# A change to a kernel

A Trainium2 kernel in raw Bass. Each change is traced through the code before it is run; then its result is given, and at the end why.

## The inputs

From the reference program:

~~~python
kernel_name = 'mk_xattn_ffn_d1_seqx_r4_1ec210'
~~~

The reference program's inputs, by name, type and shape:

~~~text
x: float32 [4, 512, 512]
ctx_512: float32 [4, 1601, 128]
L0_xattn_Wq: float32 [2048, 512]
L0_xattn_w_kc_q: float32 [16, 128, 384]
L0_xattn_w_kc_kv: float32 [16, 128, 128]
L0_xattn_W_qr: float32 [16, 384, 64]
L0_xattn_W_kr: float32 [16, 128, 64]
L0_xattn_Wo: float32 [512, 2048]
L0_ffn_router_w: float32 [512, 8]
L0_ffn_router_b: float32 [8]
L0_ffn_expert_w: float32 [8, 512, 512]
L0_ffn_expert_b: float32 [8, 512]
L0_ffn_proj_w: float32 [512, 512]
L0_ffn_proj_b: float32 [512]
L0_ffn_norm_w: float32 [512]
~~~

## The kernel

This version passes the check below. Parts that the changes do not touch are left out, as marked.

~~~python
from contextlib import ExitStack
import numpy as np
import concourse.bass as bass
from concourse import mybir
F32 = mybir.dt.float32
F32R = mybir.dt.float32r
U32 = mybir.dt.uint32
ACT = mybir.ActivationFunctionType
ALU = mybir.AluOpType
AX = mybir.AxisListType
P = 128
B, S, D = 4, 512, 512
L, C = 1601, 128
H, K, CQ, R = 16, 128, 384, 64
E = 8
LT = (L + P - 1) // P
LR = L - (LT - 1) * P
ST = S // P
KD = D // P
QT = CQ // P
CH = 402
CHUNKS = [(c * CH, min(CH, L + 1 - c * CH), min(CH, L - c * CH)) for c in range(4)]
GROUPS = [range(4 * g, min(4 * g + 4, LT)) for g in range(4)]
HW = S // 2
NT = B * ST
# ... lines 26 to 32 stand in the diff
    def __init__(self, h, n, p, fold, stored=None, next_batch=None):
        self.h, self.n, self.p, self.fold, self.stored, self.next_batch = h, n, p, fold, stored, next_batch
    def has(self, d):
        return self.h is None or 0 <= self.h + d < H
def heads_of(eng, b, step, first=True, last=True):
    n0 = b * H
    for h in (0, 1):
        step(Place(h, n0 + h, h % 2, first, stored=None if first else b))
    with eng.Fori(1, H // 2 - 1) as i:
        for p in (0, 1):
            step(Place(None, n0 + i * 2 + p, p, first))
    for h in range(H - 2, H + 1):
        step(Place(h, n0 + h, h % 2, first, next_batch=None if last else b + 1))
def batches(eng, step):
    step(0, True, False)
    with eng.Fori(1, B - 1) as b:
        step(b, False, False)
    step(B - 1, False, True)
def build(nc, x, kv, w_first, w_fold, w_score, router_w, router_b, expert_w, expert_b, proj_w,
          proj_b, norm_w, rope_q, rope_k, iota, out):
    with ExitStack() as ctx:
        sem = lambda name: ctx.enter_context(nc.semaphore(name))
        x1_dram = nc.dram_tensor("x1_scratch", (P, NT, D), F32).ap()
        fold_g = nc.dram_tensor("g_scratch", (H, P, CQ), F32).ap()
        fold_o = nc.dram_tensor("wo_scratch", (H, P, D), F32).ap()
        x1_stored = sem("x1_stored")
        with ExitStack() as mem:
            early = {name: mem.enter_context(nc.sbuf_tensor("early_" + name, shape, F32))
                     for name, shape in EARLY.items()}
        everyone = lambda v: v.rearrange("(a n) -> a n", a=1).broadcast_to([P, v.shape[0]])
# ... lines 63 to 81 stand in the diff
        kv_in = shared.enter_context(nc.sbuf_tensor("kv_in", [P, LT, C], F32))
    xnT = pair("xnT", [P, KD, S])
    wq = pair("wq", [P, D])
    wr = pair("wr", [P, 2 * CQ])
    qk = pair("qk", [P, S])
    qr = pair("qr", [P, QT, S])
    x_next = sb("x_next", [P, ST, D])
    trig_k = sb("trig_k", [P, 2, LT, C // 2])
    cos_q = sb("cos_q", [P, QT, S])
    sin_q = sb("sin_q", [P, QT, S])
    straight = sb("straight", [P, QT, S])
    turned_q = sb("turned_q", [P, QT, S])
    with ExitStack() as shared:
        fold_in = shared.enter_context(nc.sbuf_tensor("fold_in", [P, C + D], F32))
        score_in = shared.enter_context(nc.sbuf_tensor("score_in", [R, CQ + C], F32))
    xn = [sb(f"xn{p}", [P, D]) for p in (0, 1)]
    sb("fold_rest", [P, C + D + CQ + C - 2 * D])
    wq_in = sb("wq_in", [P, D])
    wr_in = sb("wr_in", [P, 2 * CQ])
    kvT = pair("kvT", [P, LT * P])
    kvl = pair("kvl", [P, LT, C])
    wo = pair("wo", [P, D])
    qc = [pair(f"qc{p}", [P, S]) for p in (0, 1)]
    ctxT = pair("ctxT", [P, S])
    e32 = [sb(f"e32_{p}", [P, L + 1]) for p in (0, 1)]
    x1 = sb("x1", [P, ST, D])
    wo_in = sb("wo_in", [P, D])
    ident = sb("ident", [P, P])
# ... lines 110 to 116 stand in the diff
    var = sb("var", [P, ST])
    std = sb("std", [P, ST])
    rstd = sb("rstd", [P, ST])
# ... lines 120 to 122 left out
    eT = [pair(f"eT{f}", [P, LT, HW]) for f in (0, 1)]
    psum = lambda name, shape: mem.enter_context(nc.psum_tensor(name, shape, F32))
# ... lines 125 to 128 left out
    tables_in, kv_loaded, x_in = sem("tables_in"), sem("kv_loaded"), sem("x_in")
    rotary_in = sem("rotary_in")
    score_loaded, fold_loaded = sem("score_loaded"), sem("fold_loaded")
    made_g, made_o, copied_g, copied_o = sem("made_g"), sem("made_o"), sem("copied_g"), sem("copied_o")
    g_stored, o_stored = sem("g_stored"), sem("o_stored")
    wq_loaded, wr_loaded, wo_loaded = sem("wq_loaded"), sem("wr_loaded"), sem("wo_loaded")
    ident_zero, ident_ready, pad_ready = sem("ident_zero"), sem("ident_ready"), sem("pad_ready")
    stat_made, var_ready, eps_added, std_ready, rstd_ready, xn_ready = (sem("stat_made"), sem("var_ready"),
        sem("eps_added"), sem("std_ready"), sem("rstd_ready"), sem("xn_ready"))
    kv_mult, kv_roped, kv_hi, kv_lo = sem("kv_mult"), sem("kv_roped"), sem("kv_hi"), sem("kv_lo")
    pro_turned, pro_hi, pro_lo = sem("pro_turned"), sem("pro_hi"), sem("pro_lo")
# ... lines 140 to 146 stand in the diff
    qb_ready, rope_mult, rope_sum = sem("qb_ready"), sem("rope_mult"), sem("rope_sum")
    rope_hi, rope_lo = sem("rope_hi"), sem("rope_lo")
    qc_ready, qc_hi, qc_lo = sem("qc_ready"), sem("qc_hi"), sem("qc_lo")
    op_ready, op_done = sem("op_ready"), sem("op_done")
    f32 = lambda ap: ap.bitcast(F32)
    with nc.Block() as block:
        @block.sync
        def _(sp):
            one = lambda t, h: t[bass.ds(h, 1)].rearrange("a p n -> (a p) n")
            def load_inputs(b, first):
                if not first:
                    sp.wait_ge(op_done, b * 64 - 60)
                sp.dma_start(x_next[:], x[bass.ds(b, 1)].rearrange("a (t p) d -> p (a t) d", p=P)).then_inc(x_in, 16)
# ... lines 160 to 162 left out
                kv_b = kv[bass.ds(b, 1)]
                sp.dma_start(kv_in[:, 0:LT - 1, :], kv_b[:, 0:(LT - 1) * P].rearrange("a (t p) c -> p (a t) c", p=P)).then_inc(kv_loaded, 16)
                sp.dma_start(kv_in[0:LR, LT - 1, :], kv_b[:, (LT - 1) * P:L].rearrange("a p c -> (a p) c")).then_inc(kv_loaded, 16)
            def load_weights(b, first, last):
                if first:
                    return load_and_fold()
                def load_query(h, free):
                    sp.wait_ge(wq_lo, free)
                    sp.dma_start(wq_in[:], one(w_first, h)[:, 0:D]).then_inc(wq_loaded, 16)
                def load_rotary(h, free):
                    sp.wait_ge(wr_lo, free)
                    sp.dma_start(wr_in[:, 0:CQ], one(w_first, h)[:, D:WQ]).then_inc(wr_loaded, 16)
                    sp.dma_start(wr_in[:, CQ:2 * CQ], one(fold_g, h)).then_inc(wr_loaded, 16)
                def load_out(h, free):
                    sp.wait_ge(wo_lo, free)
                    sp.dma_start(wo_in[:], one(fold_o, h)).then_inc(wo_loaded, 16)
# ... lines 179 to 199 left out
            def load_and_fold():
                def load_query(h):
                    sp.wait_ge(wq_lo, h)
                    sp.dma_start(wq_in[:], one(w_first, h)[:, 0:D]).then_inc(wq_loaded, 16)
                def load_rotary(h):
                    sp.wait_ge(wr_lo, h)
                    sp.dma_start(wr_in[:, 0:CQ], one(w_first, h)[:, D:WQ]).then_inc(wr_loaded, 16)
                def load_score(h):
                    sp.wait_ge(made_g, h)
                    sp.dma_start(score_in[:], one(w_score, h)).then_inc(score_loaded, 16)
                def load_fold(h):
                    sp.wait_ge(made_o, h)
                    sp.dma_start(fold_in[:], one(w_fold, h)).then_inc(fold_loaded, 16)
                def store_g(h):
                    sp.wait_ge(copied_g, h + 1)
                    sp.dma_start(one(fold_g, h), wr_in[:, CQ:2 * CQ]).then_inc(g_stored, 16)
                def store_o(h):
                    sp.wait_ge(copied_o, h + 1)
                    sp.dma_start(one(fold_o, h), wo_in[:]).then_inc(o_stored, 16)
                def place(n, has):
# ... lines 220 to 228 left out
                sp.dma_start(wq_in[:], one(w_first, 0)[:, 0:D]).then_inc(wq_loaded, 16)
                sp.dma_start(wr_in[:, 0:CQ], one(w_first, 0)[:, D:WQ]).then_inc(wr_loaded, 16)
                sp.wait_ge(pro_turned, 4)
                sp.dma_start(score_in[:], one(w_score, 0)).then_inc(score_loaded, 16)
                sp.dma_start(fold_in[:], one(w_fold, 0)).then_inc(fold_loaded, 16)
# ... lines 234 to 241 left out
                place(0, at(0))
                with sp.Fori(1, H - 3) as n:
                    place(n, lambda d: True)
                for h in range(H - 3, H):
                    place(h, at(h))
                load_inputs(1, False)
                store_o(H - 1)
            load_inputs(0, True)
            sp.dma_start(cos_q[:], rope_q[0]).then_inc(tables_in, 16)
# ... lines 251 to 258 stand in the diff
            pool.wait_ge(ident_zero, 1)
            nc.gpsimd.affine_select(out=ident[:], in_=ident[:], compare_op=ALU.not_equal, fill=1.0, base=0,
                                    pattern=[[-1, P]], channel_multiplier=1).then_inc(ident_ready, 1)
            def low(out, full, high):
                return nc.gpsimd.tensor_tensor(out, full, f32(high), ALU.subtract)
            def first_low(n):
                pool.wait_ge(wq_hi, n + 1)
                low(wq[1][:], wq_in[:], wq[0][:]).then_inc(wq_lo, 1)
            def rotary_low(n):
                pool.wait_ge(wr_hi, n + 1)
                low(wr[1][:], wr_in[:], wr[0][:]).then_inc(wr_lo, 1)
            def rope(n, m):
                pool.wait_ge(rope_mult, n * 3 + max(2, m + 1))
                nc.gpsimd.tensor_tensor(straight[:, m, :], straight[:, m, :], turned_q[:, m, :], ALU.add).then_inc(rope_sum, 1)
            def rope_low(n, m):
                pool.wait_ge(rope_hi, n * 3 + (m + 1))
                low(qr[1][:, m, :], straight[:, m, :], qr[0][:, m, :]).then_inc(rope_lo, 1)
            def head(at):
# ... lines 277 to 279 left out
                if at.has(-1):
                    pool.wait_ge(wo_hi, n)
                    low(wo[1][:], wo_in[:], wo[0][:]).then_inc(wo_lo, 1)
# ... lines 283 to 301 left out
        def _(pe):
            def split_product(out, w, xx, first, last):
# ... lines 304 to 317 stand in the diff
                    pe.wait_ge(qa_lo, n + 1)
                else:
# ... lines 320 to 322 left out
            def chain_c(n):
                pe.wait_ge(rope_mult, n * 3 + 3)
                for m in range(QT):
# ... lines 326 to 328 left out
                    mm = split_product(item_bank[:], w, [t[:, m, :] for t in qr], m == 0, m == QT - 1)
                mm.then_inc(qc_ready, 1)
            def scores(at, t, c):
# ... lines 332 to 334 left out
                if t > 0 or at.h != 0:
                    pe.wait_ge(exp_done, at.n * 16 + (4 * t + c - 3))
                q = [w[:, t * P:(t + 1) * P] for w in qc[at.p]]
                split_product(score_bank[:, c, 0:width], q, [k[:, lo:lo + width] for k in kvT], True, True).then_inc(scores_ready, 1)
            def turn(n, h, t, g, added=None):
                if g < 3:
                    last_key = min((GROUPS[g][-1] + 1) * P, L)
                    pe.wait_ge(exp_done, n * 16 + (4 * t + -(-last_key // CH)))
# ... lines 343 to 346 left out
                for i, lt in enumerate(GROUPS[g]):
                    rows = min(P, L - lt * P)
                    mm = nc.tensor.transpose(turn_bank[g % 2][0:rows, i, :], e32[t % 2][:, lt * P:lt * P + rows], ident[:])
                mm.then_inc(e_turned, 1)
            def fold_score(n, bank):
                pe.wait_ge(score_loaded, n * 16 + 16)
                for m in range(QT):
                    mm = nc.tensor.matmul(bank[:, m * P:(m + 1) * P], score_in[:, m * P:(m + 1) * P],
                                          score_in[:, CQ:CQ + C], start=True, stop=True)
                mm.then_inc(made_g, 1)
# ... lines 357 to 361 left out
            def context(n, half, part, first=False):
# ... lines 363 to 368 left out
                for lt in range(LT):
                    rows = min(P, L - lt * P)
                    mm = nc.tensor.matmul(out, kvl[kp][0:rows, lt, :], eT[half][ep][0:rows, lt, :],
                                          start=(part == 0 and lt == 0), stop=(part == 2 and lt == LT - 1))
                if part == 2:
                    mm.then_inc(pv_done, 1)
# ... lines 375 to 388 left out
            def outputs_before(n, t, bank, any_before):
                before, heads = (t - 1, 1) if t > 0 else (ST - 1, 2)
                those = [j for j in range(ST) if OUT_STAGE[j] == before and j % 2 == bank]
                return n * 4 + (those[-1] + 1 - heads * 4) if those and any_before else None
            def head(at):
                n = at.n
                for t in range(ST):
                    for c in range(4):
# ... lines 397 to 404 left out
                        if t == 0 and at.has(-1):
                            turn(n - 1, None, ST - 1, c, outputs_before(n, 0, c, at.has(-2)))
                    if t == 0:
                        if at.has(-1):
                            context(n - 1, 0, 2)
# ... lines 410 to 416 stand in the diff
                        if at.has(2) and at.fold:
                            pe.wait_ge(e_lo, n * 16 + 3)
# ... lines 419 to 442 left out
            def turn_inputs(b, first, g):
# ... lines 444 to 447 left out
                if g < 4:
                    pe.wait_ge(xn_ready, b * 4 + (g + 1))
                    for k in range(KD):
                        mm = nc.tensor.transpose(turn_bank[g % 2][:, k, :], xn[g % 2][:, k * P:(k + 1) * P], ident[:])
                else:
                    if g == 4:
                        pe.wait_ge(kv_roped, b * 2 + 2)
                    for i, lt in enumerate(GROUPS[g - 4]):
                        mm = nc.tensor.transpose(turn_bank[g % 2][:, i, :], kv_r[:, lt, :], ident[:])
                mm.then_inc(pro_turned, 1)
            def batch(b, first, last):
                n0 = b * H
# ... lines 460 to 466 stand in the diff
                for m in range(QT):
                    chain_b(n0, m)
# ... lines 469 to 478 left out
        def _(act):
            def hi(out, in_):
                return nc.scalar.activation(out, in_, ACT.Copy)
            def chain_hi(n, m):
                act.wait_ge(rope_sum, n * 3 + (m + 1))
                hi(qr[0][:, m, :], straight[:, m, :]).then_inc(rope_hi, 1)
            def turn_hi(n, h, t, g):
# ... lines 486 to 490 left out
                hi(eT[half][0][0:rows, 4 * g:4 * g + k, (t % 2) * P:(t % 2 + 1) * P], turn_bank[g % 2][0:rows, 0:k, :]).then_inc(e_hi, 1)
            def query_weights_hi(n, first=False):
                act.wait_ge(wq_loaded, n * 16 + 16)
                if not first:
                    act.wait_ge(qa_ready, n)
                hi(wq[0][:], wq_in[:]).then_inc(wq_hi, 1)
            def rotary_weights_hi(n, fold, first=False):
# ... lines 498 to 504 left out
                hi(wr[0][:], wr_in[:]).then_inc(wr_hi, 1)
            def context_hi(n, half):
                act.wait_ge(pv_done, n * 2 + (half + 1))
                cols = slice(half * HW, (half + 1) * HW)
                hi(ctxT[0][:, cols], ctx_bank[:, cols]).then_inc(ctx_hi, 1)
            def head(at):
                n = at.n
                for t in range(ST):
# ... lines 513 to 530 left out
                    if t == 3 and at.has(1):
                        act.wait_ge(qc_ready, n + 2)
                        hi(qc[1 - at.p][0][:], item_bank[:]).then_inc(qc_hi, 1)
                    if at.has(0):
                        act.wait_ge(nmax_ready, n * 4 + (t + 1))
                        for c, (lo, _, width) in enumerate(CHUNKS):
                            nc.scalar.activation(e32[t % 2][:, lo:lo + width], score_bank[:, c, 0:width], ACT.Exp,
                                                 bias=nmax[:, at.p, t:t + 1],
                                                 accum_out=sums[:, at.p, t, c:c + 1]).then_inc(exp_done, 1)
                    if t == 0 and at.has(1):
                        act.wait_ge(qa_ready, n + 2)
                        hi(qk[0][:], item_bank[:]).then_inc(qa_hi, 1)
                    if t == 1 and at.has(-1):
# ... lines 544 to 549 left out
                        hi(wo[0][:], wo_in[:]).then_inc(wo_hi, 1)
# ... lines 551 to 555 left out
            def inputs_hi(b, g):
                act.wait_ge(pro_turned, b * 8 + (g + 1))
                if g < 4:
                    hi(xnT[0][:, :, g * P:(g + 1) * P], turn_bank[g % 2][:]).then_inc(pro_hi, 1)
                else:
                    k = len(GROUPS[g - 4])
                    lo = GROUPS[g - 4][0] * P
                    hi(kvT[0][:, lo:lo + k * P], turn_bank[g % 2][:, 0:k, :].rearrange("p k c -> p (k c)")).then_inc(pro_hi, 1)
            def batch(b, first, last):
# ... lines 565 to 568 left out
                if not first:
                    act.wait_ge(op_done, n0 * 4)
                    act.dma_start(x1_dram[:, bass.ds(b * ST - ST, ST), :], x1[:]).then_inc(x1_stored, 16)
# ... lines 572 to 574 left out
                act.wait_ge(qa_ready, n0 + 1)
                hi(qk[0][:], item_bank[:]).then_inc(qa_hi, 1)
# ... lines 577 to 586 left out
                hi(kvl[0][:], kv_r[:]).then_inc(kv_hi, 1)
                act.wait_ge(qc_ready, n0 + 1)
                hi(qc[0][0][:], item_bank[:]).then_inc(qc_hi, 1)
# ... lines 590 to 594 left out
            act.dma_start(x1_dram[:, B * ST - ST:B * ST, :], x1[:]).then_inc(x1_stored, 16)
        @block.vector
        def _(dve):
            def low(out, full, high):
                return nc.vector.tensor_tensor(out, full, f32(high), ALU.subtract)
            def chain_rope(n, m, first=False):
# ... lines 601 to 603 left out
                nc.vector.tensor_tensor(straight[:, m, :], item_bank[:], cos_q[:, m, :], ALU.mult)
                if m < 2:
                    nc.vector.tensor_tensor(turned_q[:, 1 - m, :], item_bank[:], sin_q[:, m, :], ALU.mult).then_inc(rope_mult, 1)
                else:
                    nc.vector.tensor_tensor(turned_q[64:P, m, :], item_bank[0:64, :], sin_q[0:64, m, :], ALU.mult)
                    nc.vector.tensor_tensor(turned_q[0:64, m, :], item_bank[64:P, :], sin_q[64:P, m, :], ALU.mult).then_inc(rope_mult, 1)
            def turn_lo(n, t, g):
                dve.wait_ge(e_hi, n * 16 + (4 * t + g + 1))
                half, k = t // 2, len(GROUPS[g])
                rows = P if g < 3 else LR
# ... lines 614 to 624 stand in the diff
                    dve.wait_ge(wr_lo, n)
                    dve.wait_ge(g_stored, n * 16)
                nc.vector.tensor_copy(wr_in[:, CQ:2 * CQ], bank[:, 0:CQ]).then_inc(copied_g, 1)
# ... lines 628 to 633 left out
            def context_lo(n, half):
                dve.wait_ge(ctx_hi, n * 2 + (half + 1))
                cols = slice(half * HW, (half + 1) * HW)
                low(ctxT[1][:, cols], ctx_bank[:, cols], ctxT[0][:, cols]).then_inc(ctx_lo, 1)
            def add_output(n, p, j, first):
                dve.wait_ge(op_ready, n * 4 + (j + 1))
                if not first:
                    dve.wait_ge(op_done, n * 4 + (j - 3))
                out = turn_bank[j % 2][:].rearrange("p k c -> p (k c)")
                so_far = x_next if first else x1
                nc.vector.scalar_tensor_tensor(x1[:, j, :], out, recip[:, p, j:j + 1], so_far[:, j, :],
                                               ALU.mult, ALU.add).then_inc(op_done, 1)
            def norm_stats(b):
                dve.wait_ge(x_in, b * 16 + 16)
                for t in range(ST):
                    nc.vector.bn_stats(stats[:, t, :], x_next[:, t, :]).then_inc(stat_made, 1)
                dve.wait_ge(stat_made, b * 4 + 4)
                nc.vector.memset(rsum[:], 0.0)
                for t in range(ST):
                    nc.vector.bn_aggr(mv[:, t, :], stats[:, t, :]).then_inc(var_ready, 1)
                dve.wait_ge(var_ready, b * 4 + 4)
                nc.vector.tensor_scalar(var[:], mv[:, :, 1], LN_EPS, None, ALU.add).then_inc(eps_added, 1)
            def norm(b, t):
                if t == 0:
                    dve.wait_ge(std_ready, b + 1)
                    nc.vector.reciprocal(rstd[:], std[:]).then_inc(rstd_ready, 1)
# ... lines 660 to 662 left out
                nc.vector.tensor_scalar(xn[t % 2][:], x_next[:, t, :], mv[:, t, 0:1], rstd[:, t:t + 1],
                                        ALU.subtract, ALU.mult).then_inc(xn_ready, 1)
            two = lambda ap: ap.rearrange("p t (f two) -> p t f two", two=2)
            hc, fc = C // 2, C // 4
            def trig(which, lo, hi):
                return trig_k[:, which, :, lo:hi].rearrange("p t (f o) -> p t f o", o=1).broadcast_to([P, LT, hi - lo, 2])
            def rope_keys_products(b, first):
# ... lines 670 to 672 left out
                nc.vector.tensor_tensor(two(kv_t[:, :, 0:hc]), two(kv_in[:, :, hc:C]), trig(1, 0, fc), ALU.mult).then_inc(kv_mult, 1)
                nc.vector.tensor_tensor(two(kv_t[:, :, hc:C]), two(kv_in[:, :, 0:hc]), trig(1, fc, hc), ALU.mult).then_inc(kv_mult, 1)
                nc.vector.tensor_tensor(two(kv_r[:]), two(kv_in[:]), trig(0, 0, hc), ALU.mult).then_inc(kv_mult, 1)
            def rope_keys_sums(b):
                dve.wait_ge(kv_mult, b * 3 + 3)
                nc.vector.tensor_tensor(kv_r[:, :, 0:hc], kv_r[:, :, 0:hc], kv_t[:, :, 0:hc], ALU.subtract).then_inc(kv_roped, 1)
                nc.vector.tensor_tensor(kv_r[:, :, hc:C], kv_r[:, :, hc:C], kv_t[:, :, hc:C], ALU.add).then_inc(kv_roped, 1)
            def head(at):
                n = at.n
                for t in range(ST):
                    if t == 2 and at.has(-1):
                        context_lo(n - 1, 1)
                    for c, (_, _, width) in enumerate(CHUNKS):
                        if at.has(0):
                            dve.wait_ge(scores_ready, n * 16 + (4 * t + c + 1))
                            nc.vector.tensor_reduce(mx[:, c:c + 1], score_bank[:, c, 0:width], AX.X, ALU.max).then_inc(max_part, 1)
                        if t > 0 and at.has(0):
                            turn_lo(n, t - 1, c)
                        if t == 0 and at.has(-1):
                            turn_lo(n - 1, ST - 1, c)
# ... lines 693 to 702 stand in the diff
                            if at.fold:
                                copy_o(n - 1)
                        if at.has(1):
                            dve.wait_ge(qa_hi, n + 2)
                            low(qk[1][:], item_bank[:], qk[0][:]).then_inc(qa_lo, 1)
# ... lines 708 to 714 left out
                    if t == 2:
                        if at.has(1):
                            chain_rope(n + 1, 2)
                        if at.has(-1):
                            if at.h == 1 and at.stored is not None:
                                dve.wait_ge(x1_stored, at.stored * 16)
# ... lines 721 to 726 left out
                    if t == 3:
                        if at.has(1):
                            dve.wait_ge(qc_hi, n + 2)
                            low(qc[1 - at.p][1][:], item_bank[:], qc[1 - at.p][0][:]).then_inc(qc_lo, 1)
# ... lines 731 to 733 left out
                    if t == 0 and at.h == H - 1 and at.next_batch is not None:
                        dve.wait_ge(qa_ready, n + 1)
# ... lines 736 to 740 left out
            def inputs_low(b, g):
                dve.wait_ge(pro_hi, b * 8 + (g + 1))
                if g < 4:
                    low(xnT[1][:, :, g * P:(g + 1) * P], turn_bank[g % 2][:], xnT[0][:, :, g * P:(g + 1) * P]).then_inc(pro_lo, 1)
# ... lines 745 to 749 left out
            def first_rope(n, m):
                dve.wait_ge(rope_mult, n * 3 + max(2, m + 1))
                nc.vector.tensor_tensor(straight[:, m, :], straight[:, m, :], turned_q[:, m, :], ALU.add).then_inc(rope_sum, 1)
            def batch(b, first, last):
# ... lines 754 to 762 left out
                low(qk[1][:], item_bank[:], qk[0][:]).then_inc(qa_lo, 1)
# ... lines 764 to 777 left out
                low(qr[1][:, 2, :], straight[:, 2, :], qr[0][:, 2, :]).then_inc(rope_lo, 1)
                dve.wait_ge(qc_hi, n0 + 1)
                low(qc[0][1][:], item_bank[:], qc[0][0][:]).then_inc(qc_lo, 1)
# ... lines 781 to 783 left out
                low(kvl[1][:], kv_r[:], kvl[0][:]).then_inc(kv_lo, 1)
# ... lines 785 to 788 left out
            norm(0, 0)
            norm(0, 1)
# ... lines 791 to 797 stand in the diff
    with ExitStack() as whole:
        pw_in = whole.enter_context(nc.sbuf_tensor("pw_in", [P, KD, D], F32))
    pw_lo = sb("pw_lo", [P, KD, D], F32R)
# ... lines 801 to 807 stand in the diff
    ident = sb("ident2", [P, P])
    x_res, z, y = sb("x_res", [P, D]), sb("z", [P, D]), sb("y", [P, D])
    hid = [sb(f"hid{i}", [P, D]) for i in (0, 1)]
    z_res = [sb(f"z_res{p}", [P, D]) for p in (0, 1)]
    comb = [sb(f"comb{p}", [P, D]) for p in (0, 1)]
    small = sb("small", [P, 64])
    col = lambda i, n=1: small[:, i:i + n]
    stats, mv, var, std, rstd = col(0, 6), col(6, 2), col(8), col(9), col(10)
    ss, ms, rms, rrms = col(11), col(12), col(13), col(14)
    diff, ratio, den, w1, w2, idxf = col(15), col(16), col(17), col(18), col(19), col(20, 2)
    logits, top, hot1, hot2 = col(24, 8), col(32, 8), col(40, 8), col(48, 8)
    idx = sb("idx", [P, 8], U32)
    full_w = [sb(f"full_w{p}", [P, E]) for p in (0, 1)]
    psum = lambda name, shape: mem.enter_context(nc.psum_tensor(name, shape, F32))
    hid_bank = [psum(f"hid_bank{i}", [P, D]) for i in range(4)]
    comb_bank, z_bank = psum("comb_bank", [P, KD, P]), psum("z_bank", [P, KD, P])
    proj_bank, router_bank = psum("proj_bank", [P, D]), psum("router_bank", [P, D])
    names = """pw_in w_hi w_lo rw_hi rw_lo xn_in res_in res_ready id_zero id_ready
        z_stat z_mv z_var z_std z_rstd z_ready z_turned z_hi z_lo routed route_step diff_ready ratio_ready
# ... lines 827 to 843 stand in the diff
        @block.gpsimd
        def _(pool):
            nc.gpsimd.memset(ident[:], 0.0).then_inc(s["id_zero"], 1)
            pool.wait_ge(s["id_zero"], 1)
# ... lines 848 to 854 stand in the diff
                pool.wait_ge(s["fin_ready"], n + 1)
                pool.wait_ge(s["res_in"], n * 16 + 16)
                nc.gpsimd.tensor_tensor(y[:], y[:], x_res[:], ALU.add).then_inc(s["out_ready"], 1)
                pool.wait_ge(s["out_ready"], n + 1)
# ... lines 859 to 876 stand in the diff
        def _(pe):
            def split_product(out_ap, w, xx, first, last):
# ... lines 879 to 881 left out
            def turn(bank, src, done):
                for k in range(KD):
                    mm = nc.tensor.transpose(bank[:, k, :], src[:, k * P:(k + 1) * P], ident[:])
                mm.then_inc(done, 1)
            def over_width(bank, w, x_of, done):
                for k in range(KD):
                    mm = split_product(bank, [t[:, k, :] for t in w], x_of(k), k == 0, k == KD - 1)
                mm.then_inc(done, 1)
            def turn_z(n):
                pe.wait_ge(s["z_ready"], n + 1)
# ... lines 892 to 898 stand in the diff
                    if at.has(0):
                        if at.h == 0:
                            pe.wait_ge(s["w_lo"], e + 1)
                        if at.h != 0 or e >= 4:
                            pe.wait_ge(s["hid_added"], n * E + (e - 3))
                        over_width(hid_bank[e % 4][:], zT[p], lambda k: [t[:, e * KD + k, :] for t in ew], s["hid_ready"])
                    if e == 2 and at.has(-1):
                        pe.wait_ge(s["comb_step"], n * E)
# ... lines 907 to 909 left out
                    if e == 4 and at.has(-1):
                        if at.h == 1:
                            pe.wait_ge(s["w_lo"], E + 1)
                        pe.wait_ge(s["comb_lo"], n)
                        over_width(proj_bank[:], combT, lambda k: [t[:, k, :] for t in pw], s["projected"])
# ... lines 915 to 918 left out
            pe.wait_ge(s["rw_lo"], 1)
# ... lines 920 to 922 left out
        def _(act):
            def hi(out_ap, in_):
                return nc.scalar.activation(out_ap, in_, ACT.Copy)
            def z_root(n):
                act.wait_ge(s["z_var"], n + 1)
                nc.scalar.activation(std, var, ACT.Sqrt).then_inc(s["z_std"], 1)
            def z_high(n, p):
                act.wait_ge(s["z_turned"], n + 1)
                hi(zT[p][0][:], z_bank[:]).then_inc(s["z_hi"], 1)
            def ratio_of(n):
                act.wait_ge(s["diff_ready"], n + 1)
                nc.scalar.activation(ratio, diff, ACT.Exp).then_inc(s["ratio_ready"], 1)
            def tile(at):
                n, p = at.n, at.p
                for e in range(E):
                    if at.has(0):
                        act.wait_ge(s["hid_added"], n * E + (e + 1))
# ... lines 940 to 945 stand in the diff
                    if e == 4 and at.has(1):
                        z_high(n + 1, 1 - p)
# ... lines 948 to 950 left out
                    if e == 6 and at.has(1):
                        ratio_of(n + 1)
                    if e == 6 and at.has(-1):
                        act.wait_ge(s["ms_ready"], n)
                        nc.scalar.activation(rms, ms, ACT.Sqrt).then_inc(s["rms_ready"], 1)
# ... lines 956 to 974 stand in the diff
        def _(dve):
            def low(out_ap, full, high):
                return nc.vector.tensor_tensor(out_ap, full, f32(high), ALU.subtract)
            def z_stats(n):
                if not (isinstance(n, int) and n == 0):
                    dve.wait_ge(s["xn_in"], n * 16)
                nc.vector.bn_stats(stats, x_norm[:]).then_inc(s["z_stat"], 1)
                dve.wait_ge(s["z_stat"], n + 1)
                nc.vector.memset(col(56), 0.0)
                nc.vector.bn_aggr(mv, stats).then_inc(s["z_mv"], 1)
                dve.wait_ge(s["z_mv"], n + 1)
                nc.vector.tensor_scalar(var, small[:, 7:8], LN_EPS, None, ALU.add).then_inc(s["z_var"], 1)
            def z_norm(n):
                dve.wait_ge(s["z_std"], n + 1)
                nc.vector.reciprocal(rstd, std).then_inc(s["z_rstd"], 1)
# ... lines 990 to 992 left out
                nc.vector.tensor_scalar(z[:], x_norm[:], small[:, 6:7], rstd, ALU.subtract, ALU.mult).then_inc(s["z_ready"], 1)
            def z_low(n, p):
                dve.wait_ge(s["z_hi"], n + 1)
                low(zT[p][1][:], z_bank[:], zT[p][0][:]).then_inc(s["z_lo"], 1)
# ... lines 997 to 1021 stand in the diff
                dve.wait_ge(s["act_done"], n * E + (e + 1))
                w = full_w[p][:, e:e + 1]
                if e == 0:
                    dve.wait_ge(s["weights_ready"], n + 1)
                    nc.vector.tensor_scalar(comb[p][:], hid[0][:], w, None, ALU.mult).then_inc(s["comb_step"], 1)
                else:
                    dve.wait_ge(s["comb_step"], n * E + e)
                    nc.vector.scalar_tensor_tensor(comb[p][:], hid[e % 2][:], w, comb[p][:], ALU.mult, ALU.add).then_inc(s["comb_step"], 1)
            def tile(at):
                n, p = at.n, at.p
                for e in range(E):
                    if at.has(0):
                        dve.wait_ge(s["hid_ready"], n * E + (e + 1))
                        if at.h != 0 or e >= 2:
                            dve.wait_ge(s["comb_step"], n * E + (e - 1))
                        nc.vector.tensor_tensor(hid[e % 2][:], hid_bank[e % 4][:], eb[:, e, :], ALU.add).then_inc(s["hid_added"], 1)
                        if e >= 1:
# ... lines 1039 to 1044 stand in the diff
                        dve.wait_ge(s["comb_hi"], n)
                        low(combT[1][:], comb_bank[:], combT[0][:]).then_inc(s["comb_lo"], 1)
                    if e == 4 and at.has(1):
                        z_low(n + 1, 1 - p)
                    if e == 5 and at.has(-1):
# ... lines 1050 to 1053 left out
                        nc.vector.tensor_tensor(y[:], proj_bank[:], z_res[1 - p][:], ALU.add).then_inc(s["y_ready"], 1)
                    if e == 6 and at.has(-1):
                        dve.wait_ge(s["squared"], n)
                        nc.vector.tensor_scalar(ms, ss, 1.0 / D, RMS_EPS, ALU.mult, ALU.add).then_inc(s["ms_ready"], 1)
                    if e == 5 and at.has(2):
                        z_stats(n + 2)
# ... lines 1060 to 1063 left out
                    if e == 7 and at.has(-1):
                        dve.wait_ge(s["rms_ready"], n)
                        nc.vector.reciprocal(rrms, rms).then_inc(s["rrms_ready"], 1)
                        dve.wait_ge(s["rrms_ready"], n)
                        nc.vector.scalar_tensor_tensor(y[:], y[:], rrms, nw[:], ALU.mult, ALU.mult).then_inc(s["fin_ready"], 1)
                if at.has(0):
                    combine(at, E - 1)
            def weights_low(e):
# ... lines 1072 to 1083 stand in the diff
            heads_of(dve, 0, tile)
def _rope(length, dim):
    inv = np.float32(1.0) / np.float32(10000.0) ** (np.arange(0, dim, 2, dtype=np.float32) / np.float32(dim))
    f = np.arange(length, dtype=np.float32)[:, None] * inv[None, :].astype(np.float32)
    return np.repeat(np.sin(f), 2, axis=-1), np.repeat(np.cos(f), 2, axis=-1)
def _layout(inputs):
    a = {k: np.asarray(v) for k, v in inputs.items()}
    order = np.r_[0:128, 192:320, 128:192, 320:384]
    wq = a["L0_xattn_Wq"].reshape(H, K, KD, P).transpose(0, 3, 2, 1).reshape(H, P, D)
# ... lines 1093 to 1105 left out
    ew = a["L0_ffn_expert_w"].reshape(E, KD, P, D).transpose(0, 2, 1, 3)
    pw = a["L0_ffn_proj_w"].reshape(KD, P, D).transpose(1, 0, 2)
    rw = a["L0_ffn_router_w"].reshape(KD, P, E).transpose(1, 0, 2)
    iota = np.broadcast_to(np.arange(E, dtype=np.float32), (P, E))
    return {"x": a["x"], "kv": a["ctx_512"], "w_first": w_first, "w_fold": w_fold, "w_score": w_score,
            "router_w": rw, "router_b": a["L0_ffn_router_b"], "expert_w": ew, "expert_b": a["L0_ffn_expert_b"],
            "proj_w": pw, "proj_b": a["L0_ffn_proj_b"], "norm_w": a["L0_ffn_norm_w"],
            "rope_q": rope_q.astype(np.float32), "rope_k": rope_k.astype(np.float32), "iota": iota}
def kernel(**inputs):
# ... lines 1115 to 1118 left out
    args = [nc.dram_tensor(k, v.shape, mybir.dt.from_np(v.dtype), kind="ExternalInput").ap()
            for k, v in arrays.items()]
    args.append(nc.dram_tensor("out_dram", (B, S, D), F32, kind="ExternalOutput").ap())
    build(nc, *args)
    return _run(nc, [arrays], core_ids=[0]).results[0]["out_dram"]
~~~

## The check

Each version is built for the chip and then run in the instruction-level simulator with its race detector on. The run must end, and the outputs must be finite and agree with the reference within bounds. A version can fail by a data race, a semaphore race, a deadlock, NaN or inf, wrong values, a read of memory that it has not written, or a refusal by the build. The simulator fills memory that was never written with NaN and refuses most reads of bytes that still belong to an earlier tile.

## Change 1, to the kernel above

~~~diff
--- before.py
+++ after.py
@@ -26,7 +26,6 @@
 LN_EPS, RMS_EPS = 1e-5, 1e-6
 WQ = D + CQ
 OUT_STAGE = (2, 2, 3, 3)
-AK = 2
 EARLY = {"ew": [P, E * KD, D], "eb": [P, E, D], "pb": [P, D], "nw": [P, D], "x_norm": [P, D],
          "rw_in": [P, KD, E], "rb": [P, E], "lane": [P, E]}
 class Place:
@@ -63,19 +62,22 @@
         expert_inputs = [(early["x_norm"][:], x1_dram[:, 0, :]), (early["rw_in"][:], router_w),
                          (early["lane"][:], iota), (early["rb"][:], everyone(router_b)),
                          (early["pb"][:], everyone(proj_b)), (early["nw"][:], everyone(norm_w))]
+        experts_in = sem("experts_in")
+        weights_in = [sem(f"expert_weights_in{e}") for e in range(E)]
         for e in range(E):
-            expert_inputs.append((early["ew"][:, e * KD:(e + 1) * KD, :], expert_w[e]))
             expert_inputs.append((early["eb"][:, e, :], everyone(expert_b[e])))
-        experts_in = sem("experts_in")
+        expert_inputs = [(place, src, experts_in) for place, src in expert_inputs]
+        for e in range(E):
+            expert_inputs.append((early["ew"][:, e * KD:(e + 1) * KD, :], expert_w[e], weights_in[e]))
         with ExitStack() as mem:
             attention(nc, mem, sem, x, kv, w_first, w_fold, w_score, fold_g, fold_o, rope_q, rope_k,
-                      x1_dram, x1_stored, expert_inputs, experts_in)
+                      x1_dram, x1_stored, expert_inputs)
         with ExitStack() as mem:
             kept = [mem.enter_context(nc.sbuf_tensor("kept_" + name, shape, F32R if name == "ew" else F32))
                     for name, shape in EARLY.items()]
-            experts(nc, mem, sem, x1_dram, x1_stored, early, kept[0], experts_in, proj_w, out)
+            experts(nc, mem, sem, x1_dram, x1_stored, early, kept[0], experts_in, weights_in, proj_w, out)
 def attention(nc, mem, sem, x, kv, w_first, w_fold, w_score, fold_g, fold_o, rope_q, rope_k, x1_dram,
-              x1_stored, expert_inputs, experts_in):
+              x1_stored, expert_inputs):
     sb = lambda name, shape, dt=F32: mem.enter_context(nc.sbuf_tensor(name, shape, dt))
     pair = lambda name, shape: (sb(name + "_hi", shape, F32R), sb(name + "_lo", shape, F32R))
     with ExitStack() as shared:
@@ -110,7 +112,7 @@
     mx = sb("mx", [P, 4])
     nmax = sb("nmax", [P, 2, ST])
     sums = sb("sums", [P, 2, ST, 4])
-    rsum = sb("rsum", [P, 1])
+    rsum = sb("rsum", [P, ST])
     recip = sb("recip", [P, 2, ST])
     stats = sb("stats", [P, ST, 6])
     mv = sb("mv", [P, ST, 2])
@@ -140,7 +142,7 @@
     wq_hi, wq_lo, wo_hi, wo_lo = sem("wq_hi"), sem("wq_lo"), sem("wo_hi"), sem("wo_lo")
     wr_hi, wr_lo = sem("wr_hi"), sem("wr_lo")
     scores_ready, max_part, nmax_ready = sem("scores_ready"), sem("max_part"), sem("nmax_ready")
-    exp_done, sum_done, recip_done = sem("exp_done"), sem("sum_done"), sem("recip_done")
+    exp_done, sum_done = sem("exp_done"), sem("sum_done")
     e_turned, e_hi, e_lo = sem("e_turned"), sem("e_hi"), sem("e_lo")
     pv_done, ctx_hi, ctx_lo = sem("pv_done"), sem("ctx_hi"), sem("ctx_lo")
     qa_ready, qa_hi, qa_lo = sem("qa_ready"), sem("qa_hi"), sem("qa_lo")
@@ -251,8 +253,8 @@
             sp.dma_start(sin_q[:], rope_q[1]).then_inc(tables_in, 16)
             batches(sp, load_weights)
             sp.wait_ge(qc_lo, B * H)
-            for place, src in expert_inputs:
-                sp.dma_start(place, src).then_inc(experts_in, 16)
+            for place, src, arrived in expert_inputs:
+                sp.dma_start(place, src).then_inc(arrived, 16)
         @block.gpsimd
         def _(pool):
             nc.gpsimd.memset(ident[:], 0.0).then_inc(ident_zero, 1)
@@ -304,14 +306,12 @@
                 nc.tensor.matmul(out, w[0], xx[0], start=first, stop=False)
                 nc.tensor.matmul(out, w[0], xx[1], start=False, stop=False)
                 return nc.tensor.matmul(out, w[1], xx[0], start=False, stop=last)
-            def chain_a(n, part):
-                if part[0] == 0:
-                    pe.wait_ge(wq_lo, n + 1)
-                for k in part:
+            def chain_a(n):
+                pe.wait_ge(wq_lo, n + 1)
+                for k in range(KD):
                     w = [t[:, k * P:(k + 1) * P] for t in wq]
                     mm = split_product(item_bank[:], w, [t[:, k, :] for t in xnT], k == 0, k == KD - 1)
-                if part[-1] == KD - 1:
-                    mm.then_inc(qa_ready, 1)
+                mm.then_inc(qa_ready, 1)
             def chain_b(n, m):
                 if m == 0:
                     pe.wait_ge(wr_lo, n + 1)
@@ -410,7 +410,7 @@
                             if at.fold:
                                 fold_output(n - 1)
                         if at.has(1):
-                            chain_a(n + 1, range(0, KD))
+                            chain_a(n + 1)
                     if t == 1:
                         if at.has(1):
                             chain_b(n + 1, 0)
@@ -460,7 +460,7 @@
                 for g in range(4):
                     turn_inputs(b, first, g)
                 pe.wait_ge(pro_lo, b * 8 + 4)
-                chain_a(n0, range(KD))
+                chain_a(n0)
                 if first:
                     fold_score(0, ctx_bank)
                 turn_inputs(b, first, 4)
@@ -614,11 +614,11 @@
                 cols = slice((t % 2) * P, (t % 2 + 1) * P)
                 low(eT[half][1][0:rows, 4 * g:4 * g + k, cols], turn_bank[g % 2][0:rows, 0:k, :],
                     eT[half][0][0:rows, 4 * g:4 * g + k, cols]).then_inc(e_lo, 1)
-            def reciprocal(n, p, t):
-                dve.wait_ge(exp_done, n * 16 + (4 * t + 4))
-                nc.vector.tensor_reduce(rsum[:], sums[:, p, t, :], AX.X, ALU.add).then_inc(sum_done, 1)
-                dve.wait_ge(sum_done, n * 4 + (t + 1))
-                nc.vector.reciprocal(recip[:, p, t:t + 1], rsum[:]).then_inc(recip_done, 1)
+            def reciprocal(n, p):
+                dve.wait_ge(exp_done, n * 16 + 16)
+                nc.vector.tensor_reduce(rsum[:], sums[:, p], AX.X, ALU.add).then_inc(sum_done, 1)
+                dve.wait_ge(sum_done, n + 1)
+                nc.vector.reciprocal(recip[:, p], rsum[:])
             def copy_g(n, bank):
                 dve.wait_ge(made_g, n + 1)
                 if not (isinstance(n, int) and n == 0):
@@ -693,10 +693,8 @@
                     if at.has(0):
                         dve.wait_ge(max_part, n * 16 + (4 * t + 4))
                         nc.vector.tensor_reduce(nmax[:, at.p, t:t + 1], mx[:], AX.X, ALU.max, negate=True).then_inc(nmax_ready, 1)
-                    if t > 0 and at.has(0):
-                        reciprocal(n, at.p, t - 1)
-                    if t == 0 and at.has(-1):
-                        reciprocal(n - 1, 1 - at.p, ST - 1)
+                    if t == 1 and at.has(-1):
+                        reciprocal(n - 1, 1 - at.p)
                     if t == 0:
                         if at.has(-1):
                             context_lo(n - 1, 0)
@@ -791,7 +789,7 @@
             dve.wait_ge(rotary_in, 16)
             rope_keys_products(0, True)
             batches(dve, batch)
-def experts(nc, mem, sem, x1_dram, x1_stored, early, ew_lo, experts_in, proj_w, out):
+def experts(nc, mem, sem, x1_dram, x1_stored, early, ew_lo, experts_in, weights_in, proj_w, out):
     sb = lambda name, shape, dt=F32: mem.enter_context(nc.sbuf_tensor(name, shape, dt))
     pair = lambda name, shape: (sb(name + "_hi", shape, F32R), sb(name + "_lo", shape, F32R))
     ew = (sb("ew_hi", [P, E * KD, D], F32R), ew_lo)
@@ -801,7 +799,7 @@
     pw = (sb("pw_hi", [P, KD, D], F32R), pw_lo)
     whole_weights = lambda e: pw_in[:] if e == E else early["ew"][:, e * KD:(e + 1) * KD, :]
     split_weights = lambda e: tuple(w[:] for w in pw) if e == E else tuple(w[:, e * KD:(e + 1) * KD, :] for w in ew)
-    rw = pair("rw", [P, KD, E])
+    rw = sb("rw", [P, KD, 2, E], F32R)
     zT = [pair(f"zT{p}", [P, KD, P]) for p in (0, 1)]
     combT = pair("combT", [P, KD, P])
     eb, pb, nw, rb, rw_in, lane, x_norm = (early[name] for name in ("eb", "pb", "nw", "rb", "rw_in", "lane", "x_norm"))
@@ -827,17 +825,16 @@
         weights_ready hid_ready hid_added act_done comb_step comb_turned comb_hi comb_lo projected
         y_ready squared ms_ready rms_ready rrms_ready fin_ready out_ready out_stored""".split()
     s = {name: sem("x_" + name) for name in names}
-    EARLY_DMAS = 16 * (6 + 2 * E)
+    EARLY_DMAS = 16 * (6 + E)
     f32 = lambda ap: ap.bitcast(F32)
     with nc.Block() as block:
         @block.sync
         def _(sp):
-            x1_rows = x1_dram
             sp.wait_ge(x1_stored, 16 * B)
             sp.dma_start(pw_in[:], proj_w).then_inc(s["pw_in"], 16)
             def load_norm(n):
                 sp.wait_ge(s["z_ready"], n)
-                sp.dma_start(x_norm[:], x1_rows[:, bass.ds(n, 1)].rearrange("p a d -> p (a d)")).then_inc(s["xn_in"], 16)
+                sp.dma_start(x_norm[:], x1_dram[:, bass.ds(n, 1)].rearrange("p a d -> p (a d)")).then_inc(s["xn_in"], 16)
             load_norm(1)
             with sp.Fori(2, NT) as n:
                 load_norm(n)
@@ -848,7 +845,6 @@
             nc.gpsimd.affine_select(out=ident[:], in_=ident[:], compare_op=ALU.not_equal, fill=1.0, base=0,
                                     pattern=[[-1, P]], channel_multiplier=1).then_inc(s["id_ready"], 1)
             pool.wait_ge(experts_in, EARLY_DMAS)
-            x1_rows = x1_dram
             out_rows = out.rearrange("b s d -> (b s) d").rearrange("(n p) d -> p n d", p=P)
             one = lambda v, n: v[:, bass.ds(n, 1)].rearrange("p a d -> p (a d)")
             def store(n):
@@ -859,18 +855,18 @@
                 pool.dma_start(one(out_rows, n), y[:]).then_inc(s["out_stored"], 16)
             pool.wait_ge(s["z_ready"], 1)
             nc.gpsimd.tensor_tensor(z_res[0][:], z[:], pb[:], ALU.add).then_inc(s["res_ready"], 1)
-            pool.dma_start(x_res[:], x1_rows[:, 0, :]).then_inc(s["res_in"], 16)
+            pool.dma_start(x_res[:], x1_dram[:, 0, :]).then_inc(s["res_in"], 16)
             pool.wait_ge(s["z_ready"], 2)
             nc.gpsimd.tensor_tensor(z_res[1][:], z[:], pb[:], ALU.add).then_inc(s["res_ready"], 1)
             with pool.Fori(0, NT // 2 - 1) as i:
                 for p in (0, 1):
                     n = i * 2 + p
                     store(n)
-                    pool.dma_start(x_res[:], one(x1_rows, n + 1)).then_inc(s["res_in"], 16)
+                    pool.dma_start(x_res[:], one(x1_dram, n + 1)).then_inc(s["res_in"], 16)
                     pool.wait_ge(s["z_ready"], n + 3)
                     nc.gpsimd.tensor_tensor(z_res[p][:], z[:], pb[:], ALU.add).then_inc(s["res_ready"], 1)
             store(NT - 2)
-            pool.dma_start(x_res[:], x1_rows[:, NT - 1, :]).then_inc(s["res_in"], 16)
+            pool.dma_start(x_res[:], x1_dram[:, NT - 1, :]).then_inc(s["res_in"], 16)
             store(NT - 1)
             pool.wait_ge(s["out_stored"], 16 * NT)
         @block.tensor
@@ -892,7 +888,12 @@
                 turn(z_bank, z, s["z_turned"])
             def route(n, p):
                 pe.wait_ge(s["z_lo"], n + 1)
-                over_width(router_bank[:, 0:E], zT[p], lambda k: [t[:, k, :] for t in rw], s["routed"])
+                for k in range(KD):
+                    nc.tensor.matmul(router_bank[:, 0:2 * E], zT[p][0][:, k, :], rw[:, k].rearrange("p a e -> p (a e)"),
+                                     start=k == 0, stop=False)
+                    mm = nc.tensor.matmul(router_bank[:, 0:E], zT[p][1][:, k, :], rw[:, k, 0, :],
+                                          start=False, stop=k == KD - 1)
+                mm.then_inc(s["routed"], 1)
             def tile(at):
                 n, p = at.n, at.p
                 for e in range(E):
@@ -940,6 +941,8 @@
                         nc.scalar.activation(hid[e % 2][:], hid[e % 2][:], ACT.Silu).then_inc(s["act_done"], 1)
                         if at.h == 0 and e + 3 <= E:
                             weights_high(e + 3)
+                        if at.h == 0 and e == 1:
+                            z_root(1)
                     if e == 2 and at.has(-1):
                         act.wait_ge(s["comb_turned"], n)
                         hi(combT[0][:], comb_bank[:]).then_inc(s["comb_hi"], 1)
@@ -956,19 +959,15 @@
                     if e == 6 and at.has(2):
                         z_root(n + 2)
             def weights_high(e):
-                if e == 0:
-                    act.wait_ge(experts_in, EARLY_DMAS)
-                if e == E:
-                    act.wait_ge(s["pw_in"], 16)
+                act.wait_ge(s["pw_in"] if e == E else weights_in[e], 16)
                 hi(split_weights(e)[0], whole_weights(e)).then_inc(s["w_hi"], 1)
             act.wait_ge(experts_in, EARLY_DMAS)
-            hi(rw[0][:], rw_in[:]).then_inc(s["rw_hi"], 1)
+            hi(rw[:, :, 0, :], rw_in[:]).then_inc(s["rw_hi"], 1)
             z_root(0)
             z_high(0, 0)
             weights_high(0)
+            ratio_of(0)
             weights_high(1)
-            z_root(1)
-            ratio_of(0)
             weights_high(2)
             heads_of(act, 0, tile)
         @block.vector
@@ -997,25 +996,26 @@
             def pick(n):
                 def step(i, ins):
                     ins.then_inc(s["route_step"], 1)
-                    dve.wait_ge(s["route_step"], n * 9 + (i + 1))
+                    dve.wait_ge(s["route_step"], n * 10 + (i + 1))
                 dve.wait_ge(s["routed"], n + 1)
-                step(0, nc.vector.tensor_tensor(logits, router_bank[:, 0:E], rb[:], ALU.add))
+                step(0, nc.vector.tensor_tensor(logits, router_bank[:, E:2 * E], rb[:], ALU.add))
+                step(1, nc.vector.tensor_tensor(logits, router_bank[:, 0:E], logits, ALU.add))
                 nc.vector.memset(col(57), 0.0)
-                step(1, nc.vector.max(top, logits))
+                step(2, nc.vector.max(top, logits))
                 nc.vector.tensor_tensor(diff, small[:, 33:34], small[:, 32:33], ALU.subtract).then_inc(s["diff_ready"], 1)
-                step(2, nc.vector.max_index(idx[:], top, logits))
-                step(3, nc.vector.tensor_copy(idxf, idx[:, 0:2]))
+                step(3, nc.vector.max_index(idx[:], top, logits))
+                step(4, nc.vector.tensor_copy(idxf, idx[:, 0:2]))
                 nc.vector.tensor_scalar(hot1, lane[:], small[:, 20:21], None, ALU.is_equal)
-                step(4, nc.vector.tensor_scalar(hot2, lane[:], small[:, 21:22], None, ALU.is_equal))
+                step(5, nc.vector.tensor_scalar(hot2, lane[:], small[:, 21:22], None, ALU.is_equal))
             def weigh(n, p):
                 def step(i, ins):
                     ins.then_inc(s["route_step"], 1)
-                    dve.wait_ge(s["route_step"], n * 9 + (i + 1))
+                    dve.wait_ge(s["route_step"], n * 10 + (i + 1))
                 dve.wait_ge(s["ratio_ready"], n + 1)
-                step(5, nc.vector.tensor_scalar(den, ratio, 1.0, None, ALU.add))
-                step(6, nc.vector.reciprocal(w1, den))
-                step(7, nc.vector.tensor_tensor(w2, ratio, w1, ALU.mult))
-                step(8, nc.vector.tensor_scalar(hot1, hot1, w1, None, ALU.mult))
+                step(6, nc.vector.tensor_scalar(den, ratio, 1.0, None, ALU.add))
+                step(7, nc.vector.reciprocal(w1, den))
+                step(8, nc.vector.tensor_tensor(w2, ratio, w1, ALU.mult))
+                step(9, nc.vector.tensor_scalar(hot1, hot1, w1, None, ALU.mult))
                 nc.vector.scalar_tensor_tensor(full_w[p][:], hot2, w2, hot1, ALU.mult, ALU.add).then_inc(s["weights_ready"], 1)
             def combine(at, e):
                 n, p = at.n, at.p
@@ -1039,6 +1039,8 @@
                             combine(at, e - 1)
                         if at.h == 0 and e + 2 <= E:
                             weights_low(e + 2)
+                        if at.h == 0 and e == 1:
+                            z_stats(1)
                     if e == 2 and at.has(1):
                         z_norm(n + 1)
                     if e == 2 and at.has(-1):
@@ -1072,12 +1074,11 @@
                 dve.wait_ge(s["w_hi"], e + 1)
                 low(split_weights(e)[1], whole_weights(e), split_weights(e)[0]).then_inc(s["w_lo"], 1)
             dve.wait_ge(s["rw_hi"], 1)
-            low(rw[1][:], rw_in[:], rw[0][:]).then_inc(s["rw_lo"], 1)
+            low(rw[:, :, 1, :], rw_in[:], rw[:, :, 0, :]).then_inc(s["rw_lo"], 1)
             z_stats(0)
             z_norm(0)
             z_low(0, 0)
             weights_low(0)
-            z_stats(1)
             pick(0)
             weigh(0, 0)
             weights_low(1)
~~~

### Trace

1. Hunks in order.
- `AK` is dropped.
- The `expert_w` loads get eight semaphores `weights_in[e]`; the other early loads keep `experts_in`. Signatures follow.
- `rsum` goes from [P,1] to [P,ST], and `recip_done` is deleted.
- The SP load loop increments `arrived`.
- `chain_a` loses `part`; both calls change.
- `reciprocal` handles a whole head at once, is called at t == 1 for head n-1, and `sum_done` counts per head.
- `rw` becomes one F32R tensor [P,KD,2,E].
- `EARLY_DMAS` becomes 16 * (6 + E), and `x1_rows` is replaced by `x1_dram`.
- `route` writes 16 columns of `router_bank`.
- On ACT, `z_root(1)` moves into tile 0 at e == 1, `weights_high` waits `weights_in[e]`, and `ratio_of(0)` moves up.
- `pick` and `weigh` use ten steps. `z_stats(1)` moves to tile 0 at e == 1 on DVE.

2. Load counts. The starting list has 6 entries and the first loop adds 8 `eb` rows, all tagged `experts_in`: 14 loads, 224. `EARLY_DMAS` = 16 * 14 = 224. Each `weights_in[e]` gets one load, 16, and ACT waits 16. No two loads share a weight semaphore. The full increment means the data has landed. DVE's `weights_low(e)` waits `w_hi` e+1, and PE waits `w_lo`. `eb`, `rb` and `lane` on DVE are ordered through `rw_hi`, which ACT raises after `experts_in`. Closed.

3. Space. Attention tensors before `rsum` add to about 158.9 KB. The four `eT` halves take 53,248 bytes. With the small columns, the printed tensors total 212,384 bytes against about 208 KiB. What lines 120-122 allocate is left out. Growth is 12 bytes, and nothing if small tensors are padded to 32. `rsum` lies far above the early region, which ends at 88,256, so no live tensor slides into it. `rw` keeps 256 bytes.

4. `chain_a`. With range(KD) the old form waited at k = 0 and incremented after k = 3. The new one does the same, with one `qa_ready` per head.

5. Reciprocal shapes. `sums[:, p]` is [P,4,4]; X reduction gives [P,4] into `rsum[:]`; `recip[:, p]` is [P,4]. Call for n-1 at head n, t = 1: h = 1 waits `exp_done` 16 and `sum_done` 1. A middle head n = 20 handles 19, waiting 320 and 20. The drain h = 16 in batch 0 handles head 15 with 1 - p = 1, waiting 256 and 16. The first place of batch 1 has `has(-1)` false, and its h = 1 waits `sum_done` 17. One increment per head, no gap. Those exponentials were ACT's in the earlier head, so no cycle.

6. Are `sums` overwritten too early? Head n+1 shares parity with n-1. Its first exp waits `nmax_ready` (n+1)*4+1, raised on DVE after the reduce at head n. Closed. `recip` of the same parity is rewritten two heads later, after the outputs at stages 2 and 3 of head n. Closed.

7. Is `recip` complete before `add_output` reads it? `OUT_STAGE = (2, 2, 3, 3)` puts every output after t = 1. In ordinary heads, stage 2 waits `max_part` n*16+12, raised by DVE reductions issued after the reciprocal. DVE is strict FIFO, so that wait covers it. In the drain `has(0)` is false and that wait is absent. There `context_lo(n - 1, 1)` stands between the reciprocal and the first output. The Trainium skill's VectorE page warns that an adjacent same-engine read-after-write through a scalar operand reads stale, and that one intervening DVE op removes it. The values are therefore covered. A full semaphore chain would depend on which `ctx_lo` the output matmul waits for, in lines left out. A small residual doubt about a strict detector remains.

8. Do removed waits protect anything else? The old per-t `exp_done` waits on DVE guarded `sums`. `nmax` of one parity is rewritten two heads later, after the new `exp_done` wait. `score_bank` is guarded by PE's own `exp_done` wait. Nothing printed waits on `recip_done`.

9. Router. At k = 0 the first matmul with start=True clears the bank bits and writes columns 0-15 with z_hi*rw_hi and z_hi*rw_lo. The second adds z_lo*rw_hi onto 0-7, whose bits are now set. Later k accumulates. Columns 8-15 never see stop=True, but the PSUM page says the last flag has no observable effect on hardware. Sum of halves plus `rb` equals the old three products. Each DVE add takes one PSUM operand, and step 0 is waited before step 1 reads `logits`. The rearranged `rw[:, k]` is contiguous. ACT writes half 0 and DVE half 1 before `rw_lo` reaches 1, which PE waits.

10. Step numbers. `pick` uses 0-5 and `weigh` 6-9, giving n*10+1 to n*10+10. The next `pick` starts at (n+1)*10+1. Consistent. `route(n+1)` waits a `z_lo` raised after `pick(n)` on DVE, so its bank is free.

11. Start-up cycle? ACT: `weights_high(0)`, then `ratio_of(0)` waits `diff_ready` 1. DVE's `pick(0)` needs `routed` 1 and `w_hi` 1 only, so it proceeds. `weigh(0)` gets its ratio; `weights_low(1)` needs `w_hi` 2. In tile 0, e = 1, DVE adds hid, `combine` 0 needs `act_done` 1, and `weights_low(3)` needs `w_hi` 4 from ACT's e = 0. `z_stats(1)` then waits `xn_in` 16, whose load waits `z_ready` 1. ACT's `z_root(1)` waits `z_var` 2. DVE at e = 2 waits `z_std` 2 in `z_norm(1)`; ACT gets there after silu 1 and `weights_high(4)`, neither needing DVE's e = 2. No cycle. `z_root(2)` follows at e = 6 in the same order.

12. The moved `z_stats(1)` wait carried `x1_stored` into DVE and ACT earlier. `ew_hi` starts near 88,256, and its slice 7 spans about 145,600-153,792, over the attention `x1` at about 148,000-156,200, which a DMA may still be reading. `weights_high(7)` runs at e = 4 after `hid_added` 5, past DVE's `xn_in` wait at e = 1, and that load follows `sp.wait_ge(x1_stored, 16 * B)`. Slices up to 6 end below `x1`. `hid`, `comb`, `zT` lie above the `pw` tensors, beyond it. Closed.

13. `x_norm`: load 2 waits `z_ready` 2, raised by `z_norm(1)`, after `z_stats(1)` has read. `var` and `std` of tile 0 were consumed before tile 1's writes. Closed.

14. Weighing. No certain fault was found. The riskiest new access is `recip` read in the drain, covered by the intervening `context_lo` and FIFO order, though without a printed semaphore. The riskiest overlap, `ew_hi` over `x1`, closes through `xn_in`. The forecast is a pass, with a data race on `recip` as the main alternative.

Verdict before the run: it passes the check (chance of passing: 80 in 100).

### Result

The version failed with a data race.

~~~text
RaceCondition: Single-core race (core 0)
READ(recip) without proper synchronization with prior op WRITE(recip) which is DVE instruction #926, but this READ is only synchronized with DVE instructions through #925.
Prior Instruction I-10159 : DVE Reciprocal wait:S[sum_done]>=16 out=[dt.float32@recip_set+4:[[8, 128], [1, 4]]] in=[dt.float32@rsum_set:[[4, 128], [1, 4]]] 
Current Instruction I-10164 : DVE TensorScalarPtr wait:S[op_done]>=57 out=[dt.float32@x1_set:[[2048, 128], [1, 512]]] in=[dt.float32@turn_bank0_set:[[512, 128], [1, 512]], dt.float32@recip_set+4:[[8, 128], [1, 1]], dt.float32@x1_set:[[2048, 128], [1, 512]]] op0=AluOpType.mult reverse0=False op1=AluOpType.add reverse1=False apply_transpose=False is_tensor_scalar_addr=False is_scalar_tensor_tensor=True is_tensor_tensor_scan=False negate_second_output=False  update:S[op_done]++1
~~~

## Trying a fix

The read is `add_output`: `op_done`>=57 is n * 4 + (j - 3) with n = 15, j = 0, and `recip_set+4` is parity 1. The write is `nc.vector.reciprocal(recip[:, p], rsum[:])` behind `sum_done`>=16, DVE instruction #926. The change dropped its `then_inc(recip_done, 1)`, so no semaphore counts it, and the read is covered only through #925. In ordinary heads the `max_part` waits cover it from behind; in the drain `has(0)` is false and they are absent. Step 7 saw that gap but took the intervening `context_lo(n - 1, 1)` for cover; being in between gives no completion that the read waits for. A repair has to count the reciprocal and make `add_output` wait for it. Putting both on `sum_done`, two increments per head, keeps `recip_done` deleted and serves all heads and both drain outputs.

~~~diff
--- before.py
+++ after.py
@@ -618,6 +618,6 @@
                 dve.wait_ge(exp_done, n * 16 + 16)
                 nc.vector.tensor_reduce(rsum[:], sums[:, p], AX.X, ALU.add).then_inc(sum_done, 1)
-                dve.wait_ge(sum_done, n + 1)
-                nc.vector.reciprocal(recip[:, p], rsum[:])
+                dve.wait_ge(sum_done, n * 2 + 1)
+                nc.vector.reciprocal(recip[:, p], rsum[:]).then_inc(sum_done, 1)
             def copy_g(n, bank):
                 dve.wait_ge(made_g, n + 1)
@@ -638,4 +638,5 @@
             def add_output(n, p, j, first):
                 dve.wait_ge(op_ready, n * 4 + (j + 1))
+                dve.wait_ge(sum_done, n * 2 + 2)
                 if not first:
                     dve.wait_ge(op_done, n * 4 + (j - 3))
~~~

Head n raises `sum_done` to 2n+1 by the reduce and 2n+2 by the reciprocal. `add_output` at stages 2 and 3 waits 2n+2, after both were issued at t == 1, so it cannot deadlock, and the next head's reduce follows that wait. Space is unchanged and the last count is 128. The first race may have hidden a fault in the later expert block, chiefly the 16-column router group, whose columns 8-15 never see `stop=True`, or the moved `z_stats(1)`. Chance of passing: 85 in 100.

The patched version passed the check.

The patched version passed, and the patch cures the fault: the reciprocal now raises `sum_done` and every `add_output` waits for it. It was not run on a chip. The feared faults in the router group and in the moved `z_stats(1)` did not show. "both drain outputs" is wrong: four outputs, j = 0 to 3, run in two stages. The wait at j = 1 to 3 repeats that at j = 0. "A repair has to count the reciprocal" is too strict: a wait in `add_output` for the `ctx_lo` that `context_lo(n - 1, 1)` raises, an instruction issued after the reciprocal, would cover the read as the `max_part` waits do in ordinary heads. The batched reciprocal and the deletion of `recip_done` are kept.

## Why change 1 failed

The deciding rule, taken from the message, is that program order on DVE is not synchronization: a completion must be covered by a wait or an explicit drain.

The dropped increment alone does not explain the race, for no printed line waited on `recip_done` before the change. The position of the call matters. The old calls stood at t = 1 to 3 of the head's own place and, for the last column, at t == 0 of the next, directly before `context_lo(n - 1, 0)`; the one call now stands at t == 1, after it. The j = 0 output matmul behind `op_ready` likely rests on the first-half `ctx_lo`, since its columns lie in the first half; its wait is in lines left out. That increment formerly came after every reciprocal of the head; now it comes before the one call and so does not carry its completion to the read.

On a chip the Trainium skill's VectorE page says, as measured, that one intervening DVE op removes the stale scalar read, and `context_lo(n - 1, 1)` intervenes. So the checker objects where the skill's measurement expects correct data; no chip run shows it.

The trace in hindsight. Step 7 reached the right pair in the right place, then closed it with "The values are therefore covered". It used the measured effect of an intervening DVE op, which speaks for the chip, as an answer to a race detector that wants a waited completion. Step 14 repeated this: "covered by the intervening `context_lo` and FIFO order, though without a printed semaphore".

What was not compared is the old position: `reciprocal(n - 1, 1 - at.p, ST - 1)` stood before `context_lo(n - 1, 0)`, and the new call stands after it with no `then_inc`. Step 8's "Nothing printed waits on `recip_done`" was true but did not make the move safe. The counts in steps 2, 5 and 10 hold on recounting for the failing version; in the patched version `sum_done` counts two per head.

To carry over. When a producer is moved later on the DVE queue, or its increment is dropped, find for every consumer, the drain iteration included, a waited semaphore raised by the producer or by a later DVE compute instruction, or, for a consumer on DVE itself, an explicit drain between the two. An intervening op may save the value on the chip but does not satisfy the race detector.
